# A change to a kernel

A Trainium2 kernel in Tile for eight cores. Each change is traced through the code before it is run; then its result is given, and at the end why.

## The inputs

From the reference program:

~~~python
kernel_name = 'mk_xattn_ffn_d1_seqx_r4_634a4f'
~~~

The reference program's inputs, by name, type and shape, before any split over the cores:

~~~text
x: bfloat16 [8, 256, 512]
ctx_2048: bfloat16 [8, 256, 512]
L0_xattn_time_decay: bfloat16 [512]
L0_xattn_time_first: bfloat16 [512]
L0_ffn_gate_weight: bfloat16 [64, 512]
L0_ffn_Wg: bfloat16 [64, 352, 512]
L0_ffn_Wu: bfloat16 [64, 352, 512]
L0_ffn_Wd: bfloat16 [64, 512, 352]
L0_ffn_Sg: bfloat16 [704, 512]
L0_ffn_Su: bfloat16 [704, 512]
L0_ffn_Sd: bfloat16 [512, 704]
~~~

## The kernel

This version passes the check below.

~~~python
import numpy as np
from concourse import mybir
import concourse.bass as bass
from concourse.kernels.custom_comms.mesh import tile_mesh_einops_device
from concourse.libnrt import PhysicalAddress
from concourse.replica_groups import get_dma_mask_from_physical, logical_to_physical_core_id
bf = mybir.dt.bfloat16
f32 = mybir.dt.float32
i32 = mybir.dt.int32
u32 = mybir.dt.uint32
A = mybir.AluOpType
AF = mybir.ActivationFunctionType
AX = mybir.AxisListType
E8 = ("core_a", "core_b", "hbm")
RG = [list(range(8))]
NEG = -1e38
NT = 2048
DUM = 192
WKV_ORDER = (
        "kk1G kk2V kk0G P2V s2V P0V kk3G f2r2A s0G P3V dm2V P1V dr2A f22A f1r0V dm0V f1r2A d22A de2A s3G s1V B2V f2r0A n2a2G "
        "d20A dr0A dm3V f20A de0A dm1V ev2G f12A As2V dr1A d23A ev0G As0V de1A d21A f10A B0V f1r1A n2a0G den2G dn22V ev1V ev3G "
        "ln2A f11A ex2A dr3A f2r1A t10V t12G n2b2G de3A den0V f21A B1V *19 dn20G f1r3A ln0A n2c2G As1V den1V x12V f13A n2b0G ex0A "
        "f2r3A n2a1G B3V dn21V As3V den3V t11G f23A n2c0G ln1A n2b1V x10V t13V ex1A n2c1V x1b2A dn23G n2a3G x1l2V x11G x1b0A "
        "x1b1G mm2P *1 x1l1G n2b3V x1l0V mm0P *1 ln3A ex3A n2c3V x13V mm1P *1 x1b3V x1l3V mm3P "
)
def input_shard_spec():
    return {
        "x": (E8, None, None),
        "ctx_2048": (E8, None, None),
        "L0_ffn_Wg": (E8, None, None),
        "L0_ffn_Wu": (E8, None, None),
        "L0_ffn_Wd": (E8, None, None),
    }
def _const_table():
    r = np.arange(128)
    R, e, h = r // 16, (r // 2) % 8, r % 2
    j = 2 * R + h
    mprev = ((e[:, None] == e[None, :]) & (j[:, None] < j[None, :])).astype(np.float32)
    esel = (e[:, None] == np.arange(8)[None, :]).astype(np.float32)
    cols = np.stack([e * 4096.0, np.where(j == 15, (e + 1) * 4096.0, 0.0), h * 8.0 + R], 1)
    q = np.arange(16)
    p = (q[None, :] % 2) * 96 + r[:, None]
    m191 = (p == 191).astype(np.float32)
    sdum = np.where(m191 > 0, NT + DUM - 1, 0)
    return np.concatenate([mprev, esel, cols, p, m191, sdum, 1 - m191], 1).astype(np.float32)
def kernel(tc, ins, outs):
    nc = tc.nc
    x, ctx = ins["x"], ins["ctx_2048"]
    Wg, Wu, Wd = ins["L0_ffn_Wg"], ins["L0_ffn_Wu"], ins["L0_ffn_Wd"]
    Sg, Su, Sd = ins["L0_ffn_Sg"], ins["L0_ffn_Su"], ins["L0_ffn_Sd"]
    gate, td, tf = ins["L0_ffn_gate_weight"], ins["L0_xattn_time_decay"], ins["L0_xattn_time_first"]
    out = outs[0]
    V, S, G, PE = nc.vector, nc.scalar, nc.gpsimd, nc.tensor
    with (
        tc.tile_pool(name="c", bufs=1) as cp,
        tc.tile_pool(name="w", bufs=1) as wp,
        tc.tile_pool(name="dram", bufs=1, space=bass.MemoryType.DRAM) as dp,
        tc.tile_pool(name="ps", bufs=1, space=bass.MemoryType.PSUM) as pp,
        tc.tile_pool(name="r", bufs=2) as rp,
    ):
        kpc = tc.tile_pool(name="k", bufs=1)
        kp = kpc.__enter__()
        def ps(tag, bufs, shape, dt=f32):
            return pp.tile(shape, dt, tag=tag, bufs=bufs, name=f"ps{tag}")
        def after(later, earlier):
            tc.add_manual_dep(later if isinstance(later, mybir.Instruction) else later.ins, earlier.ins.name,
                              mybir.DependencyInfo(mybir.DependencyClass.NoSync, mybir.DependencyReason.DATA), reason="queue order")
        def exchange(out_ap, in_ap, stream, behind=None, trail=None, sizes=None, **pattern):
            with tc.collective(replica_groups=RG, shared_outs=[out_ap], sems=1, stream=stream) as cc:
                if behind is not None:
                    after(cc.barrier_signals[0], behind)
                inc = cc.remote_dma_broadcast_einops(out_ap, in_ap, remote_sem=cc.sems[0], sizes=sizes, **pattern)
                if trail is not None:
                    after(cc.triggers[-1], trail)
                cc.wait_inc(cc.sems[0], inc, acquire=[out_ap])
            return cc.triggers[-1]
        class Line:
            def __init__(self):
                self.last = None
            def __call__(self, i):
                if self.last is not None:
                    after(i, self.last)
                self.last = i
                return i
        class Queue:
            gate = last = None
            def group(self):
                self.gate = self.last
            def _put(self, i):
                if self.gate is not None:
                    after(i, self.gate)
                self.last = i
                return i
            def matmul(self, *a, **k):
                return self._put(nc.tensor.matmul(*a, **k))
            def transpose(self, *a, **k):
                return self._put(nc.tensor.transpose(*a, **k))
        PQ = Queue()
        PA = lambda shape, dt=f32: ps("A", 3, shape, dt)
        PT = lambda shape, dt=f32: ps("T", 1, shape, dt)
        PL = lambda shape, dt=f32: ps("L", 2, shape, dt)
        PO = lambda shape, dt=f32: ps("O", 2, shape, dt)
        S.preload_act_table_set("natural_log_exp_and_others")
        xT = cp.tile([128, 4, 256], bf, name="xT")
        vT = cp.tile([128, 4, 256], bf, name="vT")
        gTb = cp.tile([128, 4, 64], bf, name="gTb")
        nc.sync.dma_start_transpose(out=xT[:], in_=x[0, :, :])
        nc.sync.dma_start_transpose(out=vT[:], in_=ctx[0, :, :])
        nc.sync.dma_start_transpose(out=gTb[:], in_=gate[:, :])
        wu8 = cp.tile([8, 128], bf, name="wu8")
        S.dma_start(out=wu8[0:4, :], in_=td.rearrange("(k p) -> k p", p=128))
        S.dma_start(out=wu8[4:8, :], in_=tf.rearrange("(k p) -> k p", p=128))
        tab = nc.inline_tensor(_const_table(), name="xconst")
        NCOL = 128 + 8 + 3 + 64
        ct = cp.tile([128, NCOL], f32, name="ct")
        S.dma_start(out=ct[:], in_=tab[:, :])
        esel, ecol = ct[:, 128:136], ct[:, 136:139]
        pcon, m191, sdum, n191 = (ct[0:96, 139 + 16 * i:155 + 16 * i] for i in range(4))
        ones = cp.tile([128, 128], bf, name="ones")
        V.memset(ones[:], 1.0)
        onem = cp.tile([128, 128], bf, name="onem")
        V.memset(onem[:], 1.0 / 512)
        ident = cp.tile([128, 128], bf, name="ident")
        G.affine_select(out=ident[:], in_=ones[:], compare_op=A.is_equal, fill=0.0, base=0, pattern=[[-1, 128]], channel_multiplier=1)
        triu = cp.tile([128, 128], bf, name="triu")
        G.affine_select(out=triu[:], in_=ones[:], compare_op=A.is_ge, fill=0.0, base=0, pattern=[[1, 128]], channel_multiplier=-1)
        rho = cp.tile([128, 8, 192], f32, name="rho")
        G.iota(rho[:], pattern=[[4096, 8], [1, 192]], base=0, channel_multiplier=0, allow_small_or_imprecise_dtypes=True)
        mprev = cp.tile([128, 128], bf, name="mprev")
        G.tensor_copy(out=mprev[:], in_=ct[:, 0:128])
        eselb = cp.tile([128, 8], bf, name="eselb")
        G.tensor_copy(out=eselb[:], in_=esel)
        epsT = cp.tile([128, 1], f32, name="epsT")
        V.memset(epsT[:], 1e-5)
        yp = dp.tile([NT + DUM, 512], bf, name="yp")
        old = dp.tile([8, 512], bf, name="old")
        hd = dp.tile([NT + DUM, 512], bf, name="hd")
        sgT = wp.tile([128, 4, 704], bf, name="sgT")
        suT = wp.tile([128, 4, 704], bf, name="suT")
        sdT = wp.tile([128, 6, 512], bf, name="sdT")
        nc.sync.dma_start_transpose(out=sgT[:], in_=Sg[:, :])
        nc.sync.dma_start_transpose(out=suT[:], in_=Su[:, :])
        nc.sync.dma_start_transpose(out=sdT[:, 0:5, :], in_=Sd[:, 0:640])
        nc.sync.dma_start_transpose(out=sdT[:, 5:6, :], in_=Sd[:, 576:704])
        wgT = [wp.tile([128, 4, 2, 352], bf, name=f"wg{e}") for e in range(4)]
        wuT = [wp.tile([128, 4, 2, 352], bf, name=f"wu{e}") for e in range(4)]
        wdT = [wp.tile([128, 3, 2, 512], bf, name=f"wd{e}") for e in range(4)]
        load_q = Line()
        def load(send, behind=None):
            i = load_q(send())
            if behind is not None:
                tc.add_manual_dep(i.ins, behind.ins.name, mybir.DependencyInfo(mybir.DependencyClass.Sync, mybir.DependencyReason.DATA), reason="order of the DMA queue")
        def pair(i, parts=1):
            sends = []
            for w, W in ((wgT[i], Wg), (wuT[i], Wu)):
                n = 2 // parts
                for e in range(0, 2, n):
                    sends.append((w[:, :, e:e + n, :], W[2 * i + e:2 * i + e + n].rearrange("e m c -> (e m) c")))
            es = slice(2 * i, 2 * i + 2)
            wd = Wd[es].rearrange("e c m -> (e c) m")
            sends += [(wdT[i][:, 0:2], wd[:, 0:256]), (wdT[i][:, 2:3], wd[:, 224:352])]
            return [(lambda dst=dst, src=src: nc.sync.dma_start_transpose(out=dst.rearrange("p k e m -> p k (e m)"), in_=src)) for dst, src in sends]
        zt = cp.tile([128, 1024], bf, name="zt")
        V.memset(zt[:], 0.0)
        dummy = lambda d: lambda: nc.sync.dma_start(out=d[NT:NT + DUM, :].rearrange("(p k) c -> p (k c)", p=96), in_=zt[0:96, :])
        zero = lambda i: lambda: nc.sync.dma_start(out=yp[i * 256:(i + 1) * 256, :].rearrange("(p k) c -> p (k c)", p=128), in_=zt[:])
        for send in pair(0) + [dummy(hd)] + pair(1)[0:1]:
            load(send)
        vq, sq_, gq, pq = Line(), Line(), Line(), Line()
        kk = kp.tile([128, 4, 256], f32, name="kk")
        xc = kp.tile([128, 4, 256], f32, name="xc")
        sq = kp.tile([128, 4, 256], bf, name="sq")
        rs = kp.tile([128, 256], f32, name="rs")
        mp = PA([128, 256])
        for k in range(4):
            pq(PE.matmul(mp[:], lhsT=onem[:], rhs=xT[:, k, :], start=(k == 0), stop=(k == 3)))
        wups = PL([128, 8], bf)
        pq(PE.transpose(wups[:], wu8[:], ident[0:8, 0:8]))
        wu = cp.tile([128, 8], f32, name="wu")
        nw = cp.tile([128, 4], f32, name="nw")
        nu = cp.tile([128, 4], f32, name="nu")
        gmp = PL([128, 64])
        for k in range(4):
            pq(PE.matmul(gmp[:], lhsT=onem[:], rhs=gTb[:, k, :], start=(k == 0), stop=(k == 3)))
        vp = PA([128, 256])
        for k in range(4):
            vq(V.tensor_tensor(out=xc[:, k, :], in0=xT[:, k, :], in1=mp[:], op=A.subtract))
            sq_(S.activation(out=sq[:, k, :], in_=xc[:, k, :], func=AF.Square))
            pq(PE.matmul(vp[:], lhsT=onem[:], rhs=sq[:, k, :], start=(k == 0), stop=(k == 3)))
        gc = kp.tile([128, 4, 64], f32, name="gc")
        vq(V.tensor_tensor(out=gc[:], in0=gTb[:], in1=gmp[:].unsqueeze(1).to_broadcast([128, 4, 64]), op=A.subtract))
        ghi = cp.tile([128, 4, 64], bf, name="ghi")
        gq(G.tensor_copy(out=ghi[:], in_=gc[:]))
        glo = cp.tile([128, 4, 64], bf, name="glo")
        gq(G.tensor_tensor(out=glo[:], in0=gc[:], in1=ghi[:], op=A.subtract))
        sq_(S.activation(out=wu[:, 4:8], in_=wups[:, 4:8], func=AF.Copy))
        sq_(S.activation(out=nw[:], in_=wups[:, 0:4], func=AF.Exp))
        sq_(S.activation(out=nu[:], in_=wups[:, 4:8], func=AF.Copy, scale=-1.0))
        sq_(S.activation(out=wu[:, 0:4], in_=nw[:], func=AF.Copy, scale=-1.0))
        sq_(S.activation(out=rs[:], in_=vp[:], func=AF.Ln, bias=epsT[:]))
        sq_(S.activation(out=rs[:], in_=rs[:], func=AF.Exp, scale=-0.5))
        Pp = kp.tile([128, 4, 257], f32, name="Pp")
        Ap = kp.tile([128, 4, 257], f32, name="Ap")
        Bp = kp.tile([128, 4, 257], f32, name="Bp")
        G.memset(Pp[:, :, 0:1], NEG)
        G.memset(Ap[:, :, 0:1], 0.0)
        G.memset(Bp[:, :, 0:1], 0.0)
        x1 = kp.tile([128, 4, 256], f32, name="x1")
        x1b = cp.tile([128, 4, 256], bf, name="x1b")
        x1l = kp.tile([128, 4, 256], bf, name="x1l")
        lgp = PA([128, 2, 64])
        mp2 = PA([128, 256])
        names = ("dec", "d2", "e1", "e2", "ev")
        tmps = [{nm: kp.tile([128, 256], f32, name=f"w{nm}{c}")[:] for nm in names} for c in range(4)]
        for c in range(4):
            tmps[c]["s"] = tmps[c]["n2"] = kk[:, c, :]
            tmps[c]["den"] = xc[:, c, :]
        chunks_done = []
        def stage(op, c, eng):
            t = tmps[c]
            nw_c, u_c, nu_c, w_c = nw[:, c:c + 1], wu[:, 4 + c:5 + c], nu[:, c:c + 1], wu[:, c:c + 1]
            P0, A0, B0 = Pp[:, c, 0:256], Ap[:, c, 0:256], Bp[:, c, 0:256]
            vc = vT[:, c, :]
            E = {"V": V, "A": S, "G": G, "P": PE}[eng]
            def relu(out, bias, flip, flip_bias):
                if eng == "A":
                    return S.activation(out=out, in_=t["s"], func=AF.Relu, bias=flip_bias if flip else bias, scale=-1.0 if flip else 1.0)
                return V.tensor_scalar(out=out, in0=t["s"], scalar1=bias, scalar2=0.0, op0=A.add, op1=A.min if flip else A.max)
            def tt(out, a, b, o):
                return E.tensor_tensor(out=out, in0=a, in1=b, op=o)
            def ex(out, a, scale):
                return S.activation(out=out, in_=a, func=AF.Exp, scale=scale)
            if op == "kk":
                return tt(kk[:, c, :], xc[:, c, :], rs[:], A.mult)
            if op == "P":
                return V.tensor_tensor_scan(out=Pp[:, c, 1:257], data0=w_c.to_broadcast([128, 256]), data1=kk[:, c, :], initial=NEG, op0=A.add, op1=A.max)
            if op == "s":
                return tt(t["s"], kk[:, c, :], P0, A.subtract)
            if op == "dr":
                return relu(t["dec"], nw_c, False, None)
            if op == "de":
                return ex(t["dec"], t["dec"], -1.0)
            if op == "dm":
                return E.tensor_scalar(out=t["d2"], in0=t["s"], scalar1=nw_c, scalar2=0.0, op0=A.add, op1=A.min)
            if op == "d2":
                return ex(t["d2"], t["d2"], 1.0)
            if op == "f1r":
                return relu(t["e1"], u_c, False, None)
            if op == "f1":
                return ex(t["e1"], t["e1"], -1.0)
            if op == "f2r":
                t["flip"] = eng == "A"
                return relu(t["e2"], u_c, True, nu_c)
            if op == "f2":
                return ex(t["e2"], t["e2"], -1.0 if t["flip"] else 1.0)
            if op == "B":
                return V.tensor_tensor_scan(out=Bp[:, c, 1:257], data0=t["dec"], data1=t["d2"], initial=0.0, op0=A.mult, op1=A.add)
            if op == "ev":
                return tt(t["ev"], t["d2"], vc, A.mult)
            if op == "As":
                return V.tensor_tensor_scan(out=Ap[:, c, 1:257], data0=t["dec"], data1=t["ev"], initial=0.0, op0=A.mult, op1=A.add)
            if op == "den":
                return tt(t["den"], t["e1"], B0, A.mult)
            if op == "dn2":
                return tt(t["den"], t["den"], t["e2"], A.add)
            if op == "ln":
                return S.activation(out=t["den"], in_=t["den"], func=AF.Ln)
            if op == "ex":
                return ex(t["den"], t["den"], -1.0)
            if op == "n2a":
                return tt(t["n2"], t["e2"], vc, A.mult)
            if op == "t1":
                return tt(t["ev"], t["e1"], A0, A.mult)
            if op == "n2b":
                return tt(t["n2"], t["n2"], t["ev"], A.add)
            if op == "n2c":
                return tt(t["n2"], t["n2"], t["den"], A.mult)
            if op == "x1":
                return tt(x1[:, c, :], t["n2"], xT[:, c, :], A.add)
            if op == "x1b":
                return S.activation(out=x1b[:, c, :], in_=x1[:, c, :], func=AF.Copy) if eng == "A" else E.tensor_copy(out=x1b[:, c, :], in_=x1[:, c, :])
            if op == "x1l":
                return tt(x1l[:, c, :], x1[:, c, :], x1b[:, c, :], A.subtract)
            first, last = not chunks_done, len(chunks_done) == 3
            chunks_done.append(c)
            pq(PE.matmul(mp2[:], lhsT=onem[:], rhs=x1b[:, c, :], start=first, stop=last))
            for a, b in ((x1b, ghi), (x1b, glo), (x1l, ghi)):
                for tt_ in range(2):
                    i = pq(PE.matmul(lgp[:, tt_, :], lhsT=a[:, c, tt_ * 128:(tt_ + 1) * 128], rhs=b[:, c, :],
                                     start=(first and b is ghi and a is x1b and tt_ == 0), stop=(last and a is x1l and tt_ == 1)))
            return i
        lines = {"V": vq, "A": sq_, "G": gq, "P": pq}
        warm_ps = PL([64, 256])
        def warm(n):
            for _ in range(n):
                i = pq(PE.matmul(warm_ps[:], lhsT=ident[:, 0:64], rhs=zt[:, 0:256], start=True, stop=True))
                yield i
        for word in WKV_ORDER.split():
            if word[0] == "*":
                behind = vq.last.ins.name
                for i in warm(int(word[1:])):
                    tc.add_manual_dep(i.ins, behind, mybir.DependencyInfo(mybir.DependencyClass.Sync, mybir.DependencyReason.DATA), reason="in time with the scan")
                continue
            lines[word[-1]](stage(word[:-2], int(word[-2]), word[-1]))
        wkv_pool = gq.last
        xb2 = cp.tile([128, 4, 256], bf, name="xb2")
        vtp = PL([128, 2])
        tps = [PO([128, 512], bf), PT([128, 512], bf)]
        for k in range(4):
            vq(V.tensor_tensor(out=xb2[:, k, :], in0=x1[:, k, :], in1=mp2[:], op=A.subtract))
            sq_(S.activation(out=sq[:, k, :], in_=xb2[:, k, :], func=AF.Square))
        for what, k in (("turn", 0), ("turn", 1), ("var", 0), ("turn", 2), ("var", 1), ("turn", 3), ("var", 2), ("var", 3)):
            for t in range(2):
                if what == "turn":
                    pq(PE.transpose(tps[t][:, k * 128:(k + 1) * 128], xb2[:, k, t * 128:(t + 1) * 128], ident[:]))
                else:
                    pq(PE.matmul(vtp[:, t:t + 1], lhsT=sq[:, k, t * 128:(t + 1) * 128], rhs=onem[:, 0:1], start=(k == 0 and t == 0), stop=(k == 3 and t == 1)))
            if what == "turn" and k < 2:
                for _ in warm(1):
                    pass
        rst = cp.tile([128, 2], f32, name="rst")
        sq_(S.activation(out=rst[:], in_=vtp[:], func=AF.Ln, bias=epsT[:]))
        sq_(S.activation(out=rst[:], in_=rst[:], func=AF.Exp, scale=-0.5))
        PQ.last = pq.last
        shs = {}
        def shared_mm(which, t, half, pool):
            PQ.group()
            ps_ = pool([128, 352])
            for k in range(4):
                PQ.matmul(ps_[:], lhsT=xb2[:, k, t * 128:(t + 1) * 128], rhs=(sgT, suT)[which][:, k, half * 352:(half + 1) * 352], start=(k == 0), stop=(k == 3))
            shs[which, t, half] = ps_
        shared_mm(0, 0, 0, PA)
        shared_mm(1, 0, 0, PA)
        gm = kp.tile([128, 2, 8], f32, name="gm")
        vq(V.tensor_reduce(out=gm[:].rearrange("p t g -> p (t g)"), in_=lgp[:].rearrange("p t (g e) -> p (t g) e", e=8), axis=AX.X, op=A.max))
        g8 = kp.tile([128, 2, 8], f32, name="g8")
        for t in range(2):
            vq(V.max(out=g8[:, t, :], in_=gm[:, t, :]))
        pen = kp.tile([128, 2, 8], f32, name="pen")
        vq(V.tensor_tensor(out=pen[:], in0=gm[:], in1=g8[:, :, 2:3].to_broadcast([128, 2, 8]), op=A.is_ge))
        vq(V.tensor_scalar(out=pen[:], in0=pen[:], scalar1=-1.0, scalar2=1e30, op0=A.add, op1=A.mult))
        ml = kp.tile([128, 2, 64], f32, name="ml")
        vq(V.tensor_tensor(out=ml[:].rearrange("p t (g e) -> p (t g) e", e=8), in0=lgp[:].rearrange("p t (g e) -> p (t g) e", e=8),
                           in1=pen[:].rearrange("p t g -> p (t g)").unsqueeze(2).to_broadcast([128, 16, 8]), op=A.add))
        nb = kp.tile([128, 2], f32, name="nb")
        vq(V.scalar_tensor_tensor(out=nb[:], in0=g8[:, :, 0], scalar=-1.0, in1=rst[:], op0=A.mult, op1=A.mult))
        m8 = kp.tile([128, 2, 8], f32, name="m8")
        for t in range(2):
            vq(V.max(out=m8[:, t, :], in_=ml[:, t, :]))
        sel = kp.tile([128, 2, 64], bf, name="sel")
        vq(V.tensor_tensor(out=sel[:], in0=ml[:], in1=m8[:, :, 5:6].to_broadcast([128, 2, 64]), op=A.is_ge))
        ex = kp.tile([128, 2, 64], f32, name="ex")
        den_s = kp.tile([128, 2], f32, name="den_s")
        for t in range(2):
            sq_(S.activation(out=ex[:, t, :], in_=lgp[:, t, :], func=AF.Exp, scale=rst[:, t:t + 1], bias=nb[:, t:t + 1], accum_out=den_s[:, t:t + 1]))
        htok = cp.tile([128, 2, 512], bf, name="htok")
        for t in range(2):
            vq(V.tensor_scalar(out=htok[:, t, :], in0=tps[t][:], scalar1=rst[:, t:t + 1], scalar2=None, op0=A.mult))
        vq(V.reciprocal(out=den_s[:], in_=den_s[:]))
        wsel = kp.tile([128, 2, 64], bf, name="wsel")
        for t in range(2):
            vq(V.scalar_tensor_tensor(out=wsel[:, t, :], in0=ex[:, t, :], scalar=den_s[:, t:t + 1], in1=sel[:, t, :], op0=A.mult, op1=A.mult))
        LW = cp.tile([64, 2, 256], bf, name="LW")
        lwp = [PO([64, 256]), warm_ps]
        PQ.group()
        for t in range(2):
            PQ.matmul(lwp[t][:, 0:128], lhsT=sel[:, t, :], rhs=triu[:], start=True, stop=True)
        shared_mm(0, 0, 1, PA)
        PQ.group()
        for t in range(2):
            PQ.matmul(lwp[t][:, 128:256], lhsT=wsel[:, t, :], rhs=ident[:], start=True, stop=True)
        shared_mm(1, 0, 1, PL)
        vq(V.tensor_copy(out=LW[:, 0, :], in_=lwp[0][:]))
        lw_act = S.activation(out=LW[:, 1, :], in_=lwp[1][:], func=AF.Copy)
        X = cp.tile([128, 260], bf, name="X")
        hdv = hd[0:NT, :].rearrange("(k R p) f -> k R p f", R=8, k=2)
        sent = exchange(hdv[0], htok[:, 0, :], "h", behind=wkv_pool, repeat="R p f -> S R p f")
        sent = exchange(X[:, 0:256], LW[:], "w", behind=wkv_pool, trail=sent, rearrange="R (S e) h f -> S (R e h) f")
        sent = exchange(hdv[1], htok[:, 1, :], "g", behind=wkv_pool, trail=sent, repeat="R p f -> S R p f")
        kpc.__exit__(None, None, None)
        lpc = tc.tile_pool(name="late", bufs=1, reuse_waits="tile")
        lt = lpc.__enter__()
        sact = cp.tile([128, 6, 256], bf, name="sact")
        base = cp.tile([128, 2, 512], f32, name="base")
        ats = [rp.tile([128, 704], bf, name="at") for _ in range(2)]
        def shared_gate(t, half):
            sg = rp.tile([128, 352], bf, name="sg")
            after(S.activation(out=sg[:], in_=shs[0, t, half][:], func=AF.Silu, scale=rst[:, t:t + 1]), lw_act)
            V.scalar_tensor_tensor(out=ats[t][:, half * 352:(half + 1) * 352], in0=shs[1, t, half][:], scalar=rst[:, t:t + 1], in1=sg[:], op0=A.mult, op1=A.mult)
        def shared_turn(t):
            PQ.group()
            ps_ = PT([128, 6, 128], bf)
            for c in range(6):
                m0 = c * 128 if c < 5 else 576
                PQ.transpose(ps_[:, c, :], ats[t][:, m0:m0 + 128], ident[:])
            if t == 0:
                V.tensor_copy(out=sact[:, :, 0:128], in_=ps_[:])
            else:
                S.activation(out=sact[:, :, 128:256], in_=ps_[:], func=AF.Copy)
        outs_ps = {}
        def shared_out(t, cs=range(6)):
            PQ.group()
            if 0 in cs:
                outs_ps[t] = PO([128, 512])
            o = outs_ps[t]
            tok = slice(t * 128, (t + 1) * 128)
            for c in cs:
                lo = 64 if c == 5 else 0
                PQ.matmul(o[:], lhsT=sact[lo:128, c, tok], rhs=sdT[lo:128, c, :], start=(c == 0), stop=False)
            if 5 in cs:
                for k in range(4):
                    PQ.matmul(o[:, k * 128:(k + 1) * 128], lhsT=x1b[:, k, tok], rhs=ident[:], start=False, stop=(k == 3))
                S.activation(out=base[:, t, :], in_=o[:], func=AF.Copy)
        shared_gate(0, 0)
        shared_gate(0, 1)
        shared_mm(0, 1, 0, PA)
        shared_mm(1, 1, 0, PA)
        shared_gate(1, 0)
        shared_turn(0)
        shared_mm(0, 1, 1, PA)
        cnt = cp.tile([128, 1], f32, name="cnt")
        V.tensor_copy(out=cnt[:], in_=X[:, 127:128])
        cps = PL([128, 16])
        PQ.group()
        PQ.matmul(cps[:, 0:1], lhsT=mprev[:], rhs=X[:, 127:128], start=True, stop=True)
        PQ.matmul(cps[:, 8:16], lhsT=X[:, 127:128].to_broadcast([128, 128]), rhs=eselb[:], start=True, stop=True)
        shared_mm(1, 1, 1, PA)
        shared_gate(1, 1)
        ab = cp.tile([128, 2], f32, name="ab")
        V.tensor_tensor(out=ab[:, 0:1], in0=cps[:, 0:1], in1=ecol[:, 0:1], op=A.add)
        V.tensor_scalar(out=ab[:, 1:2], in0=ab[:, 0:1], scalar1=cnt[:], scalar2=ecol[:, 1:2], op0=A.add, op1=A.max)
        nem = cp.tile([128, 8], f32, name="nem")
        V.tensor_scalar(out=nem[:], in0=cps[:, 8:16], scalar1=-1.0, scalar2=191.0, op0=A.add, op1=A.max)
        V.scalar_tensor_tensor(out=rho[:, :, 191], in0=nem[:], scalar=-191.0, in1=rho[:, :, 191], op0=A.add, op1=A.add)
        V.tensor_scalar(out=X[:, 256:257], in0=cps[:, 0:1], scalar1=-1.0, scalar2=None, op0=A.mult)
        V.scalar_tensor_tensor(out=X[:, 257:258], in0=cps[:, 0:1], scalar=-1.0, in1=X[:, 256:257], op0=A.mult, op1=A.subtract)
        G.tensor_copy(out=X[:, 258:259], in_=ecol[:, 2:3])
        oh = cp.tile([128, 8, 192], bf, name="oh")
        tokf = cp.tile([96, 16], f32, name="tokf")
        wsl = cp.tile([96, 16], f32, name="wsl")
        pl = cp.tile([96, 16], f32, name="pl")
        idg = cp.tile([96, 16], i32, name="idg")
        ids = cp.tile([96, 16], i32, name="ids")
        tmp = cp.tile([96, 16], f32, name="tmp")
        chain, m01s = [], []
        def finish(steps):
            for _ in steps:
                pass
        def lists(e0, e1, PS=PL):
            es, gs, n = slice(e0, e1), slice(2 * e0, 2 * e1), e1 - e0
            qs = range(2 * e0, 2 * e1)
            ga = rp.tile([128, 2, 192], bf, name="ga")
            first = V.tensor_scalar(out=ga[:, 0:n, :], in0=rho[:, es, :], scalar1=ab[:, 0:1], scalar2=None, op0=A.is_ge)
            if chain:
                after(first, chain[-1])
            chain.append(first)
            hot = V.scalar_tensor_tensor(out=oh[:, es, :], in0=rho[:, es, :], scalar=ab[:, 1:2], in1=ga[:, 0:n, :], op0=A.is_lt, op1=A.mult)
            chain.append(hot)
            if m01s:
                after(hot, m01s[-1])
            yield
            lhs = lambda q: oh[:, q // 2, (q % 2) * 96:(q % 2) * 96 + 96]
            sp = PS([96, 4, 4])
            PQ.group()
            for i, q in enumerate(qs):
                PQ.matmul(sp[:, i, 0:3], lhsT=lhs(q), rhs=X[:, 256:259], start=True, stop=True)
            found = V.scalar_tensor_tensor(out=pl[:, gs], in0=sp[:, 0:2 * n, 0], scalar=1.0, in1=pst[:, gs], op0=A.add, op1=A.add)
            after(found, chain[-1])
            V.tensor_tensor(out=pl[:, gs], in0=pl[:, gs], in1=sp[:, 0:2 * n, 1], op=A.add)
            V.tensor_scalar(out=tokf[:, gs], in0=sp[:, 0:2 * n, 2], scalar1=128.0, scalar2=None, op0=A.mult)
            lps = []
            for q0 in range(2 * e0, 2 * e1, 2):
                if q0 > 2 * e0:
                    yield
                    PQ.group()
                lp = PL([96, 2, 256])
                lw = rp.tile([96, 2, 128], f32, name="lw")
                for i in range(2):
                    PQ.matmul(lp[:, i, :], lhsT=lhs(q0 + i), rhs=X[:, 0:256], start=True, stop=True)
                for i in range(2):
                    qc = slice(q0 + i, q0 + i + 1)
                    j1 = rp.tile([96, 128], bf, name="j1")
                    V.tensor_scalar(out=j1[:], in0=lp[:, i, 0:128], scalar1=pl[:, qc], scalar2=0.0, op0=A.is_lt, op1=A.add, accum_out=tmp[:, qc])
                S.activation(out=lw[:], in_=lp[:, :, 128:256], func=AF.Copy)
                lps.append((q0, lp, lw))
            V.tensor_tensor(out=tokf[:, gs], in0=tokf[:, gs], in1=tmp[:, gs], op=A.add)
            V.scalar_tensor_tensor(out=tmp[:, gs], in0=tokf[:, gs], scalar=float(NT), in1=pcon[:, gs], op0=A.is_ge, op1=A.mult)
            found = V.tensor_tensor(out=idg[:, gs], in0=tokf[:, gs], in1=tmp[:, gs], op=A.add)
            chain.append(found)
            after(V.tensor_tensor(out=tokf[:, gs], in0=tokf[:, gs], in1=tmp[:, gs], op=A.add), found)
            for q0, lp, lw in lps:
                yield
                found = chain[-1]
                for i in range(2):
                    qc = slice(q0 + i, q0 + i + 1)
                    j2 = rp.tile([96, 128], bf, name="j2")
                    weigh = V.scalar_tensor_tensor(out=j2[:], in0=lp[:, i, 0:128], scalar=pl[:, qc], in1=lw[:, i, :], op0=A.is_equal, op1=A.mult, accum_out=wsl[:, qc])
                    after(weigh, found)
                chain.append(weigh)
            V.tensor_tensor(out=wsl[:, gs], in0=wsl[:, gs], in1=m191[:, gs], op=A.max)
            V.tensor_tensor(out=tmp[:, gs], in0=tokf[:, gs], in1=n191[:, gs], op=A.mult)
            V.tensor_tensor(out=ids[:, gs], in0=tmp[:, gs], in1=sdum[:, gs], op=A.add)
            yield
        l0, l1 = lists(0, 1, PO), lists(1, 2, PO)
        next(l0)
        pst = cp.tile([96, 16], f32, name="pst")
        V.tensor_tensor(out=pst[:].rearrange("p (e h) -> p e h", h=2), in0=m191.rearrange("p (e h) -> p e h", h=2),
                        in1=nem[0:96, :].unsqueeze(2).to_broadcast([96, 8, 2]), op=A.mult)
        pst_op = V.tensor_tensor(out=pst[:], in0=pst[:], in1=pcon, op=A.max)
        thr = cp.tile([128, 1], f32, name="thr")
        thr_op = V.tensor_scalar(out=thr[:], in0=cps[:, 0:1], scalar1=-1.0, scalar2=192.0, op0=A.mult, op1=A.add)
        after(pst_op, chain[-1])
        after(thr_op, chain[-1])
        shared_out(0, range(0, 2))
        next(l0)
        next(l1)
        shared_out(0, range(2, 6))
        shared_turn(1)
        next(l1)
        finish(l0)
        finish(l1)
        l23 = lists(2, 4, PT)
        next(l23)
        shared_out(1, range(0, 2))
        next(l23)
        shared_out(1, range(2, 4))
        next(l23)
        gts, bts = {}, {}
        def gather(e, behind=None):
            gts[e] = []
            for q in (2 * e, 2 * e + 1):
                gt = rp.tile([96, 512], bf, name="gt", bufs=8)
                got = G.indirect_dma_start(out=gt[:], out_offset=None, in_=hd[:, :],
                                           in_offset=bass.IndirectOffsetOnAxis(ap=idg[:, q:q + 1].bitcast(u32), axis=0))
                if behind is not None:
                    after(got, behind)
                gts[e].append(gt)
            return got
        def turn(e, behind=None, halves=(0, 1)):
            PQ.group()
            cs = slice(halves[0] * 96, halves[-1] * 96 + 96)
            bt_ps = PT([128, 4, 192], bf)
            for hh in halves:
                for k in range(4):
                    PQ.transpose(bt_ps[:, k, hh * 96:(hh + 1) * 96], gts[e][hh][:, k * 128:(k + 1) * 128], ident[0:96, 0:96])
            if e not in bts:
                bts[e] = rp.tile([128, 4, 192], bf, name="bt")
            if 1 <= e <= 4 or e == 0 and halves == (0,):
                S.activation(out=bts[e][:, :, cs], in_=bt_ps[:, :, cs], func=AF.Copy)
                return
            copy = V.tensor_copy(out=bts[e][:, :, cs], in_=bt_ps[:, :, cs])
            if behind is not None:
                after(copy, behind)
            chain.append(copy)
        def up(e, halves=(0, 1), between=None):
            wg, wu_ = (w[e // 2][:, :, e % 2, :] for w in (wgT, wuT))
            bt, n = bts[e], 96 * len(halves)
            cs = slice(halves[0] * 96, halves[0] * 96 + n)
            act, sgl = (rp.tile([128, 3, 192], bf, name=name)[:, :, 0:n] for name in ("act", "sgl"))
            PQ.group()
            g01, u01, gu2 = PA([128, 2, n]), PA([128, 2, n]), PA([128, 2, n])
            for dst, wt in ((g01, wg), (u01, wu_)):
                for c in range(2):
                    for k in range(4):
                        PQ.matmul(dst[:, c, :], lhsT=wt[:, k, c * 128:(c + 1) * 128], rhs=bt[:, k, cs], start=(k == 0), stop=(k == 3))
            S.activation(out=sgl[:, 0:2, :], in_=g01[:], func=AF.Silu)
            m01s.append(V.tensor_tensor(out=act[:, 0:2, :], in0=u01[:], in1=sgl[:, 0:2, :], op=A.mult))
            if between is not None:
                between()
                PQ.group()
            for i, wt in enumerate((wg, wu_)):
                for k in range(4):
                    PQ.matmul(gu2[:, i, :], lhsT=wt[:, k, 224:352], rhs=bt[:, k, cs], start=(k == 0), stop=(k == 3))
            S.activation(out=sgl[:, 2, :], in_=gu2[:, 0, :], func=AF.Silu)
            gated = V.tensor_tensor(out=act[:, 2, :], in0=gu2[:, 1, :], in1=sgl[:, 2, :], op=A.mult)
            for hh in halves:
                acts[e, hh] = (act, (hh - halves[0]) * 96)
            return gated
        def down(e, hh):
            wd = wdT[e // 2][:, :, e % 2, :]
            q = 2 * e + hh
            act, h0 = acts.pop((e, hh))
            hs = slice(h0, h0 + 96)
            ot = rp.tile([96, 512], bf, name="ot", bufs=6)
            ca = 512 if e < 6 else 288
            for cs, pool in ((slice(0, ca), PO), (slice(ca, 512), PL)):
                if cs.start == 512:
                    continue
                o = pool([96, 512])
                PQ.group()
                PQ.matmul(o[:, cs], lhsT=act[:, 0, hs], rhs=wd[:, 0, cs], start=True, stop=False)
                PQ.matmul(o[:, cs], lhsT=act[0:96, 1, hs], rhs=wd[0:96, 1, cs], start=False, stop=False)
                PQ.matmul(o[:, cs], lhsT=act[:, 2, hs], rhs=wd[:, 2, cs], start=False, stop=True)
                if cs.start == 0:
                    S.activation(out=ot[:, cs], in_=o[:, cs], func=AF.Copy, scale=wsl[:, q:q + 1])
                else:
                    V.tensor_scalar(out=ot[:, cs], in0=o[:, cs], scalar1=wsl[:, q:q + 1], scalar2=None, op0=A.mult)
                yield
            if hh == 1:
                nc.sync.dma_start(out=old[e:e + 1, :], in_=ot[95:96, :])
            sc = G.indirect_dma_start(out=yp[:, :], out_offset=bass.IndirectOffsetOnAxis(ap=ids[:, q:q + 1].bitcast(u32), axis=0),
                                      in_=ot[:], in_offset=None, compute_op=A.add)
            if hh == 1:
                tc.declare_no_dep(sc.ins, scs[2 * e].ins, reason="the two halves of one expert's slots hold distinct rows")
            for p in (scs[2 * e - 2:2 * e] if e else ()):
                tc.add_manual_dep(sc.ins, p.ins.name, mybir.DependencyInfo(mybir.DependencyClass.Sync, mybir.DependencyReason.DATA),
                                  reason="the experts' rows add up one expert after the other")
            scs.append(sc)
            PQ.group()
        acts, scs = {}, []
        every = [lt.tile([128, 7, 256], bf, name=f"every{i}") for i in range(4)]
        mark = cp.tile([1, 4], f32, name="mark")
        late_loads = {0: [zero(i) for i in range(4)], 1: [zero(i) for i in range(4, 8)] + [dummy(yp)], 3: pair(1, 2)[2:] + pair(2, 2) + pair(3, 2)}
        marked = None
        for e in range(4):
            got = gather(e, marked)
            marked = G.memset(mark[:, e:e + 1], 0.0)
            after(marked, got)
            for send in late_loads.get(e, ()):
                load(send, marked)
        turn(0, halves=(0,))
        shared_out(1, range(4, 6))
        next(l23)
        turn(0, chain[-1], halves=(1,))
        for e in range(6):
            if e == 0:
                up(0, (0,))
                ls = lists(4, 6)
                next(ls)
            if e == 2:
                ls = lists(6, 8)
                next(ls)
            gated = up(e, (0, 1) if e else (1,))
            if e == 0:
                next(l23)
            if e in (1, 3):
                chain.append(gated)
                finish(ls)
            turn(e + 1, gated)
            if e in (0, 2):
                next(ls)
            if 0 < e < 5:
                gather(e + 3, scs[-1])
            for hh in range(2):
                finish(down(e, hh))
            if e in (0, 2):
                next(ls)
        late = scs[-1]
        for e in (6, 7):
            gated = up(e, (0,))
            if e == 6:
                turn(7, gated)
            early = down(e, 0)
            up(e, (1,), between=lambda: next(early))
            finish(early)
            finish(down(e, 1))
        th = cp.tile([64, 2], f32, name="th")
        exchange(th[:], thr[:], "w", behind=late, sizes={"h": 2, "e": 8}, rearrange="G (S e h) f -> S (G e) (h f)")
        ovf = cp.tile([64, 2, 128], bf, name="ovf")
        for t in range(2):
            V.scalar_tensor_tensor(out=ovf[:, t, :], in0=LW[:, t, 0:128], scalar=th[:, t:t + 1], in1=LW[:, t, 128:256], op0=A.is_ge, op1=A.mult)
        ypv = yp[0:NT, :].rearrange("(k S p) (h c) -> k h S p c", S=8, k=2, h=2)
        ov = out.rearrange("r (k p) (h c) -> k h p r c", p=128, h=2)
        ol = cp.tile([64, 512], bf, name="ol")
        ys = [lt.tile([128, 8, 256], bf, name=f"ys{i}") for i in range(4)]
        idle_ps = PA([128, 512])
        PQ.group()
        for _ in range(22):
            PQ.matmul(idle_ps[:], lhsT=ident[:], rhs=zt[:, 0:512], start=True, stop=True)
        PQ.group()
        fin = [cp.tile([128, 256], bf, name=f"fin{i}") for i in range(4)]
        with tc.collective(replica_groups=RG, shared_outs=[ol[:]] + [t[:] for t in ys + every], sems=10, stream="y") as cc:
            after(cc.barrier_signals[0], late)
            part, done, home, sent = cc.sems[0:4], cc.sems[4], cc.sems[5:9], cc.sems[9]
            def send(i):
                return cc.remote_dma_broadcast_einops(ys[i][:], ypv[i // 2, i % 2], remote_sem=part[i], local_sem=done, rearrange="R S p c -> S p R c")
            inc_ol = cc.remote_dma_broadcast_einops(ol[:], old[:, :], remote_sem=part[0], local_sem=done, repeat="R e c -> S (R e) c")
            incs = [send(i) for i in range(3)]
            for i in range(4):
                if i == 1:
                    incs.append(send(3))
                if i == 0:
                    cc.wait_inc(part[0], inc_ol + incs[0], acquire=[ol[:], ys[0][:]])
                else:
                    cc.wait_inc(part[i], incs[i], acquire=[ys[i][:]])
                t, h = i // 2, i % 2
                cs = slice(h * 256, (h + 1) * 256)
                o = PO([128, 256])
                for r in range(8):
                    PQ.matmul(o[:], lhsT=ident[:], rhs=ys[i][:, r, :], start=(r == 0), stop=False)
                PQ.matmul(o[:], lhsT=ovf[:, t, :], rhs=ol[:, cs], start=False, stop=True)
                V.tensor_tensor(out=fin[i][:], in0=o[:], in1=base[:, t, cs], op=A.add)
                for arm in tc.SwitchCoreId([mybir.EngineType.Pool]):
                    me = arm.logical % 8
                    phys = lambda r: logical_to_physical_core_id(arm.logical - me + r, arm.node_id_4)
                    root = phys(0)
                    pa = PhysicalAddress.from_phys(root, node_id=arm.node_id_4)
                    if me:
                        mask = get_dma_mask_from_physical(arm.pa.phys, root)
                        cc.remote_dma(every[i][:, me - 1, :], fin[i][:], remote_sem=home[i], local_sem=sent, pid=pa.pnc, routing_id=pa.rid,
                                      dma_engine_mask=mask)
                        if i == 3:
                            cc.wait_inc(sent, 4 * bin(mask).count("1"), acquire_for_writing=[f[:] for f in fin], block_collective=True)
                    else:
                        n = sum(bin(get_dma_mask_from_physical(phys(r), root)).count("1") for r in range(1, 8))
                        cc.wait_inc(home[i], n, acquire=[every[i][:]])
            cc.wait_inc(done, 5 * nc.gpsimd.remote_dma_broadcast_local_sem_inc, acquire_for_writing=[old[:, :], yp[0:NT, :]], block_collective=True)
        with tc.If(nc.sync.partition_id() == 0):
            own = lambda i: nc.sync.dma_start(out=ov[i // 2, i % 2][:, 0, :], in_=fin[i][:])
            rest = lambda i: nc.sync.dma_start(out=ov[i // 2, i % 2][:, 1:8, :], in_=every[i][:])
            for store, i in ((own, 0), (own, 1), (rest, 0), (own, 2), (rest, 1), (own, 3), (rest, 2), (rest, 3)):
                store(i)
        lpc.__exit__(None, None, None)
~~~

## The check

Each version is built for the chip and then run in the instruction-level simulator with its race detector on. The run must end, and the outputs must be finite and agree with the reference within bounds. A version can fail by a data race, a semaphore race, a deadlock, NaN or inf, wrong values, a read of memory that it has not written, or a refusal by the build. The simulator fills memory that was never written with NaN and refuses most reads of bytes that still belong to an earlier tile. Tile gives a tile its slot at its first write; tiles of one tag take their slots in the order in which the code first writes them, while other ready work may be reordered; a deadlock over slots is found when the kernel is built. The race detector takes semaphore waits and drains, with what follows from them, as order. Queue order serves between TensorE's matmuls and transposes, except in the row-tile case below; on another engine it does not order a compute instruction's write after an earlier compute instruction's read, whatever the distance. It also counts as data races, when nothing orders them, two engines on one PSUM bank and 32-partition quadrant, reads included; two matmuls from different row tiles of one tiling mode into one bank and quadrant; and two Pool instructions in which different Q7 cores both read or both write the same 16 partitions, the cores being counted from each operand's start partition. A wait on an engine's compute instruction covers its earlier compute instructions. Most reads of SBUF or PSUM bytes last written under another tensor's name are refused, padding included.

## Change 1, to the kernel above

~~~diff
--- before.py
+++ after.py
@@ -370,8 +370,9 @@
         for t in range(2):
             PQ.matmul(lwp[t][:, 128:256], lhsT=wsel[:, t, :], rhs=ident[:], start=True, stop=True)
         shared_mm(1, 0, 1, PL)
-        vq(V.tensor_copy(out=LW[:, 0, :], in_=lwp[0][:]))
-        lw_act = S.activation(out=LW[:, 1, :], in_=lwp[1][:], func=AF.Copy)
+        for t in range(2):
+            vq(V.tensor_copy(out=LW[:, t, :], in_=lwp[t][:]))
+        last_exp = sq_.last
         X = cp.tile([128, 260], bf, name="X")
         hdv = hd[0:NT, :].rearrange("(k R p) f -> k R p f", R=8, k=2)
         sent = exchange(hdv[0], htok[:, 0, :], "h", behind=wkv_pool, repeat="R p f -> S R p f")
@@ -385,7 +386,7 @@
         ats = [rp.tile([128, 704], bf, name="at") for _ in range(2)]
         def shared_gate(t, half):
             sg = rp.tile([128, 352], bf, name="sg")
-            after(S.activation(out=sg[:], in_=shs[0, t, half][:], func=AF.Silu, scale=rst[:, t:t + 1]), lw_act)
+            after(S.activation(out=sg[:], in_=shs[0, t, half][:], func=AF.Silu, scale=rst[:, t:t + 1]), last_exp)
             V.scalar_tensor_tensor(out=ats[t][:, half * 352:(half + 1) * 352], in0=shs[1, t, half][:], scalar=rst[:, t:t + 1], in1=sg[:], op0=A.mult, op1=A.mult)
         def shared_turn(t):
             PQ.group()
@@ -393,10 +394,7 @@
             for c in range(6):
                 m0 = c * 128 if c < 5 else 576
                 PQ.transpose(ps_[:, c, :], ats[t][:, m0:m0 + 128], ident[:])
-            if t == 0:
-                V.tensor_copy(out=sact[:, :, 0:128], in_=ps_[:])
-            else:
-                S.activation(out=sact[:, :, 128:256], in_=ps_[:], func=AF.Copy)
+            S.activation(out=sact[:, :, t * 128:(t + 1) * 128], in_=ps_[:], func=AF.Copy)
         outs_ps = {}
         def shared_out(t, cs=range(6)):
             PQ.group()
@@ -417,13 +415,13 @@
         shared_mm(1, 1, 0, PA)
         shared_gate(1, 0)
         shared_turn(0)
-        shared_mm(0, 1, 1, PA)
         cnt = cp.tile([128, 1], f32, name="cnt")
         V.tensor_copy(out=cnt[:], in_=X[:, 127:128])
         cps = PL([128, 16])
         PQ.group()
         PQ.matmul(cps[:, 0:1], lhsT=mprev[:], rhs=X[:, 127:128], start=True, stop=True)
         PQ.matmul(cps[:, 8:16], lhsT=X[:, 127:128].to_broadcast([128, 128]), rhs=eselb[:], start=True, stop=True)
+        shared_mm(0, 1, 1, PA)
         shared_mm(1, 1, 1, PA)
         shared_gate(1, 1)
         ab = cp.tile([128, 2], f32, name="ab")
@@ -511,20 +509,13 @@
         thr_op = V.tensor_scalar(out=thr[:], in0=cps[:, 0:1], scalar1=-1.0, scalar2=192.0, op0=A.mult, op1=A.add)
         after(pst_op, chain[-1])
         after(thr_op, chain[-1])
-        shared_out(0, range(0, 2))
         next(l0)
+        shared_out(0, range(0, 3))
         next(l1)
-        shared_out(0, range(2, 6))
+        next(l1)
         shared_turn(1)
-        next(l1)
-        finish(l0)
-        finish(l1)
-        l23 = lists(2, 4, PT)
-        next(l23)
-        shared_out(1, range(0, 2))
-        next(l23)
-        shared_out(1, range(2, 4))
-        next(l23)
+        shared_out(0, range(3, 6))
+        shared_out(1, range(0, 3))
         gts, bts = {}, {}
         def gather(e, behind=None):
             gts[e] = []
@@ -611,39 +602,49 @@
         every = [lt.tile([128, 7, 256], bf, name=f"every{i}") for i in range(4)]
         mark = cp.tile([1, 4], f32, name="mark")
         late_loads = {0: [zero(i) for i in range(4)], 1: [zero(i) for i in range(4, 8)] + [dummy(yp)], 3: pair(1, 2)[2:] + pair(2, 2) + pair(3, 2)}
-        marked = None
-        for e in range(4):
-            got = gather(e, marked)
-            marked = G.memset(mark[:, e:e + 1], 0.0)
-            after(marked, got)
+        marked = [None]
+        def fetch(e):
+            got = gather(e, marked[0])
+            marked[0] = G.memset(mark[:, e:e + 1], 0.0)
+            after(marked[0], got)
             for send in late_loads.get(e, ()):
-                load(send, marked)
+                load(send, marked[0])
+        fetch(0)
+        fetch(1)
         turn(0, halves=(0,))
-        shared_out(1, range(4, 6))
-        next(l23)
+        shared_out(1, range(3, 6))
         turn(0, chain[-1], halves=(1,))
+        l23 = lists(2, 4, PT)
         for e in range(6):
             if e == 0:
                 up(0, (0,))
-                ls = lists(4, 6)
+                next(l23)
+                gated = up(0, (1,))
+                finish(l0)
+                next(l23)
+            else:
+                if e in (1, 3):
+                    ls = lists(e + 3, e + 5)
+                    next(ls)
+                gated = up(e)
+                chain.append(gated)
+                if e == 1:
+                    finish(l1)
+                    finish(l23)
+                if e in (2, 4):
+                    finish(ls)
+            turn(e + 1, gated)
+            if e in (1, 3):
                 next(ls)
-            if e == 2:
-                ls = lists(6, 8)
-                next(ls)
-            gated = up(e, (0, 1) if e else (1,))
+            if 1 < e:
+                gather(e + 2, scs[-1])
+            finish(down(e, 0))
             if e == 0:
                 next(l23)
+                fetch(2)
+                fetch(3)
+            finish(down(e, 1))
             if e in (1, 3):
-                chain.append(gated)
-                finish(ls)
-            turn(e + 1, gated)
-            if e in (0, 2):
-                next(ls)
-            if 0 < e < 5:
-                gather(e + 3, scs[-1])
-            for hh in range(2):
-                finish(down(e, hh))
-            if e in (0, 2):
                 next(ls)
         late = scs[-1]
         for e in (6, 7):
~~~

### Trace

1. The hunks in order.
 a. LW: both `LW[:, t, :]` copies go on Vector through `vq`; the Silu anchor `lw_act` becomes `last_exp = sq_.last`. Buffers: `LW`, and `lwp[0]` (tag O) and `warm_ps` (tag L).
 b. `shared_turn`: both copies of the T tile into `sact` go to Scalar.
 c. `shared_mm(0, 1, 1, PA)` moves behind the two `cps` matmuls (tags A, L).
 d. `shared_out` is split 3+3 and interleaved with `l0`/`l1`; `finish(l0)`, `finish(l1)` and the creation of `l23` leave this place.
 e. The gather loop becomes `fetch(e)`, called for 0 and 1 before the expert loop and for 2 and 3 inside trip 0.
 f. The expert loop advances `l23`, `l0`, `l1` and `ls` at new points (tags L, T, and `lw`, `ga` of the `rp` pool); `gather(e + 3)` becomes `gather(e + 2)` from trip 2.

2. Hunk a. Does `warm_ps` have a legal reader in Vector? It is PSUM fp32 [64, 256], read by one `tensor_copy` into bf16 SBUF; one PSUM input is within the Trainium skill's limit for a Vector instruction. All 256 columns of each `lwp[t]` are written by the two matmuls (0:128 and 128:256). `sq_.last` is the last `ex` activation, so the Silu anchor exists. Closed.

3. Hunk b. Scalar reads a bf16 T tile in PSUM, which the PSUM page of the Trainium skill allows at any dtype; the write is to SBUF. For `t = 0` the columns are 0:128, for `t = 1` 128:256, as before. Closed.

4. Hunk c. Tag A has three slots. Order of A after the WKV part: shs[0,0,0], shs[1,0,0], shs[0,0,1], shs[0,1,0], shs[1,1,0], shs[0,1,1], shs[1,1,1]. The order inside the tag is unchanged, and the `shared_gate` readers precede the reuses. `cps` is still fully written in the columns that are read (0, 8:16). Closed.

5. Generators must be counted for d to f. With n = 1, `lists` stops at: Y1 after `hot`; Y2 after `sp`, one `lp`, and `idg`; Y3 after the `weigh` pair and `ids`. With n = 2: Y1 after `hot`; Y2 after `sp` and first `lp`; Y3 after second `lp` and `idg`; Y4 after the first `weigh` pair; Y5 after the second pair and `ids`.

6. Hunk d. `l0` gets two steps in all (idg columns 0:2 set), `l1` two steps (idg 2:4 set). `pst` is written before the second `l0` step. Tag O order: sp of l0, outs_ps[0], sp of l1, outs_ps[1]. Could outs_ps[1] starve? sp of l1 has its readers traced in `next(l1)` number two, before `shared_out(1, range(0, 3))`, so one slot frees. Closed. What remains open here: the `weigh` instructions of `l0` and `l1` are not yet traced, and each reads `lp[:, i, 0:128]`. So both L slots (`bufs` 2) stay occupied: one by the `lp` of `l0`, one by the `lp` of `l1`.

7. Hunk e. Are the gather indices there? `fetch(0)` reads idg 0:2, `fetch(1)` reads 2:4, both set in step 6. `fetch(2)` and `fetch(3)` need idg 4:8, set by the third `l23` step, which stands just before them. Tag `gt` has 8 slots for 2 gathers per expert, 8 tiles for experts 0 to 3. Closed.

8. Hunk f, trip e = 0. `up(0, (0,))`; `next(l23)` to Y1; `up(0, (1,))`; `finish(l0)` traces the `weigh` pair of `l0`, so its L slot is released; `next(l23)` to Y2 writes `sp` in T and the first `lp`, which takes the slot of `l0`. `wsl` of expert 0 is set before `down(0, 0)`. So far each needed slot has its release behind earlier work.

9. Then `turn(1, gated)`, `down(0, 0)`, and the third `next(l23)`, which does `PQ.group()` and `lp = PL([96, 2, 256])` with its first write in `PQ.matmul(lp[:, i, :], ...)`. Tag L now holds the `lp` of `l1` and the first `lp` of `l23`. Which instruction frees either one? For the first `lp` of `l23`, its `weigh` comes in step four of that generator, traced by `finish(l23)` at e = 1. For the `lp` of `l1`, its `weigh` comes in `finish(l1)`, also at e = 1. Neither is traced yet.

10. Could the scheduler pull the `weigh` of `l1` forward, since other ready work may be reordered? At e = 1 the lines are `gated = up(e)`, `chain.append(gated)`, `finish(l1)`. The generator resumes at `found = chain[-1]`, which is that `gated`, and does `after(weigh, found)`. So the `weigh` of `l1` may be scheduled only behind `gated` of `up(1)`, a Vector multiply that reads `gu2`.

11. Can `up(1)` run before the second `lp`? `Queue._put` puts each matmul behind `self.gate`, and `group()` sets the gate to `self.last`. After the second `lp` matmuls of `l23`, `last` is one of them. `down(0, 1)` begins with `PQ.group()`, so its three matmuls stand behind that one; the closing `PQ.group()` and the one in `up(1)` put the `gu2` matmuls behind those. The chain is therefore: second `lp` of `l23` → `down(0, 1)` → `up(1)` matmuls → `gated` → `weigh` of `l1` → release of the L slot → second `lp` of `l23`. It closes on itself.

12. Does the other slot open the ring? The first `lp` of `l23` is released after its `weigh`, which has `after(weigh, found)` with the `idg` add of `l23` as `found`; that add follows the `tmp` accumulations reading the second `lp`. That route also needs the second `lp`. No third slot exists: `PL` is `ps("L", 2, ...)`. In the version before, `finish(l0)` and `finish(l1)` stood ahead of `l23`, which is why two slots sufficed there.

13. Remaining places. Trips e = 1 to 5: `ls = lists(4, 6)` sets idg 8:12 by its third step at the end of e = 1, ahead of `gather(4)` at e = 2; `lists(6, 8)` likewise at e = 3, ahead of `gather(6)` at e = 4. Every `turn(e + 1)` has a gather before it (e = 5 calls `turn(6)`, gathered at e = 4). No name is undefined while the Python is traced, so tracing reaches the scheduler.

14. Weighing: the slot cycle of steps 9 to 12 consists of explicit ordering edges and a two-slot tag, so it holds on every schedule and is met while slots are assigned, before any data is simulated. No other fault was found ahead of it. The forecast is a deadlock over the L slots, found at build.

Verdict before the run: it deadlocks (chance of passing: 3 in 100).

### Result

The version deadlocked.

~~~text
concourse.bass_interp.DeadlockException: Deadlock detected!
Tile psL_808 (needed by I-810, InstMatmult from kernel.py::95) is waiting for a slot of tag 'L' of pool 'ps' (bufs=2); all of that tag's slots are held by psL_609, psL_779.
If the tiles on a line above must be live at the same time, raise bufs= for their tag or give some of them another tag.
Core 0, ins I-811, InstMatmult from kernel.py::95 deadlocked waiting for instruction I-810, InstMatmult from kernel.py::95 to start in instruction I-811
Core 0, ins I-813, InstTensorScalarPtr from kernel.py::481 deadlocked waiting for instruction I-811, InstMatmult from kernel.py::95 to complete in instruction I-813
Core 0, ins I-813, InstTensorScalarPtr from kernel.py::481 deadlocked waiting for instruction I-810, InstMatmult from kernel.py::95 to complete in instruction I-813
Core 0, ins I-815, InstTensorScalarPtr from kernel.py::481 deadlocked waiting for instruction I-813, InstTensorScalarPtr from kernel.py::481 to start in instruction I-815
Core 0, ins I-816, InstActivation from kernel.py::482 deadlocked waiting for instruction I-811, InstMatmult from kernel.py::95 to complete in instruction I-816
Core 0, ins I-816, InstActivation from kernel.py::482 deadlocked waiting for instruction I-813, InstTensorScalarPtr from kernel.py::481 to complete in instruction I-816
Core 0, ins I-816, InstActivation from kernel.py::482 deadlocked waiting for instruction I-815, InstTensorScalarPtr from kernel.py::481 to complete in instruction I-816
Core 0, ins I-816, InstActivation from kernel.py::482 deadlocked wai
~~~

## Trying a fix

Steps 9 to 12 found it: `psL_808`, first written by I-810, is the second `lp` of `l23`; `psL_609` and `psL_779` are likely the `lp` tiles of `l1` and `l23`. `finish(l1)` must precede that `lp`; it also frees `lw`. The message is cut.

~~~diff
--- before.py
+++ after.py
@@ -622,4 +622,5 @@
                 gated = up(0, (1,))
                 finish(l0)
+                finish(l1)
                 next(l23)
             else:
@@ -630,5 +631,4 @@
                 chain.append(gated)
                 if e == 1:
-                    finish(l1)
                     finish(l23)
                 if e in (2, 4):
~~~

Both older `lp` and `lw` tiles now get their last reader before `l23` takes its two of each, and the `weigh` of `l1` waits only for that of `l0`. Until `finish(l23)` in trip 1 nothing else asks for L. In later trips `sp` frees a slot for the second `lp`, and each gather finds its indices. PSUM stays at eight banks. The main risk left is a race or a hidden ordering ring in the rearranged loop. Chance of passing: 85 in 100.

The patched version passed the check.

The run confirms that finishing `l1` before the L draws of `l23` opens the ring and that no second fault was hidden behind it; the patched version was not run on a chip. The patch cures the fault. It gives up one part of the change, the delay of `l1`'s `weigh` to trip 1. The move also gives the `lw` of `l1` its last reader sooner, but the code shows no ring through `lw` alone: the matmuls of `up(1)` stand behind the second `lp` of `l23`, not behind the copy into its `lw`. No run tested `lw` alone.

## Why change 1 failed

The rule is the code's: a tile of a full tag waits for the last use of an older one, so at least one older tile must have a last use that no ordering edge puts behind work queued after the waiting tile's first write. Before the change, both generators were finished ahead of `l23`. In the patched version the `weigh` of `l1` resumes with `chain[-1]` at the last `weigh` of `l0`, which is not behind the waiting tile.

On a chip. The build stops while the instructions are being ordered, so no program exists and nothing reaches a chip.

The trace in hindsight. Steps 9 to 11 decided it: the missing `weigh` of `l1`, its edge to `gated` of `up(1)`, and the `PQ.group()` chain. The message confirms the tag, the two slots and the tile that waits; which generators own the two holders stays likely.

Step 12 is false in "with the `idg` add of `l23` as `found`". `found = chain[-1]` is read when the generator resumes, in `finish(l23)` after `finish(l1)`, so it is the last `weigh` of `l1`. The slot stays held all the same, because that `weigh` is itself in the ring. The pass of the patched version bears out that step 6's open point, the `weigh` of `l1` not yet traced, was the one to close.

To carry over. When a change delays the part of a Python generator that releases a PSUM slot, count that tag's live tiles at every new draw, and read `chain[-1]` as it stands when the generator resumes: the release that the draw waits for must not be queued behind work that follows the draw.
